# A change to a kernel

A Trainium2 kernel in raw Bass. Each change is traced through the code before it is run; then its result is given, and at the end why.

## The inputs

The reference program's inputs, by name, type and shape:

~~~text
L0_attn_x: float32 [8, 1024, 512]
L0_attn_W1: float32 [512, 3072]
L0_attn_b1: float32 [3072]
L0_attn_W2: float32 [1024, 512]
L0_attn_b2: float32 [512]
L0_attn_init_h: float32 [1024]
L0_ffn_gate_w: float32 [512, 32]
L0_ffn_shared_gate_w: float32 [512, 1024]
L0_ffn_shared_up_w: float32 [512, 1024]
L0_ffn_shared_down_w: float32 [1024, 512]
L0_ffn_routed_gate_w: float32 [32, 512, 1024]
L0_ffn_routed_up_w: float32 [32, 512, 1024]
L0_ffn_routed_down_w: float32 [32, 1024, 512]
~~~

## The kernel

This version passes the check below. Parts that the changes do not touch are left out, as marked.

~~~python
from contextlib import ExitStack
import concourse.bass as bass
from concourse import mybir
ALU = mybir.AluOpType
ACT = mybir.ActivationFunctionType
F32 = mybir.dt.float32
F32R = mybir.dt.float32r
BF16 = mybir.dt.bfloat16
I32 = mybir.dt.int32
U32 = mybir.dt.uint32
AX_X = mybir.AxisListType.X
P = 128
CHUNK = 512
TILES = CHUNK // P
# ... lines 15 to 18 left out
class Shapes:
    def __init__(self, x, W1, gate_w, sgw):
        self.B, self.S, self.D = x.shape
        self.T = self.B * self.S
        self.KD = self.D // P
        self.DIN = W1.shape[1] // 3
        self.NB = self.DIN // P
        self.E = gate_w.shape[1]
        self.I = sgw.shape[1]
        self.NI = self.I // P
        self.NCH = self.T // CHUNK
        self.NT = self.T // P
        self.NU = self.T // UNIT + self.E * SIZES[0]
        self.MOST = (self.T - 1) // PIECE
        self.ROWS = self.NU * UNIT // P + 1
class Kit:
    def __init__(self, nc, ctx):
        self.nc, self.ctx, self.sems = nc, ctx, []
        ctx.callback(self.clear)
# ... lines 38 to 41 left out
    def sb(self, name, shape, dt=F32):
        return self.ctx.enter_context(self.nc.sbuf_tensor(name, shape, dt))
    def ps(self, name, shape, dt=F32):
        return self.ctx.enter_context(self.nc.psum_tensor(name, shape, dt))
    def sem(self, name):
        self.sems.append(self.nc.alloc_semaphore(name))
        return self.sems[-1]
def settle(eng, settled):
    eng.sem_inc(settled, 1)
def matmul_pairs(pe, out, w, x, start, stop):
    pe.matmul(out, w[0], x[0], start=start, stop=False)
    pe.matmul(out, w[0], x[1], start=False, stop=False)
    return pe.matmul(out, w[1], x[0], start=False, stop=stop)
def round_hi(act, hi, raw, done):
    act.activation(hi, raw, ACT.Copy).then_inc(done, 1)
def leave_lo(eng, lo, raw, hi, done):
    eng.tensor_tensor(lo, raw, hi, ALU.subtract).then_inc(done, 1)
def at_least(eng, sem, value):
    if not isinstance(value, int) or value > 0:
        eng.wait_ge(sem, value)
# ... lines 62 to 72 stand in the diff
        self.early_w2 = [e[:, 3] for e in early]
    def hi(self, kb):
        return self.w1[0][:, (kb + self.NB - EARLY) % self.NB]
    def lo(self, kb):
        return self.w1[1][:, kb]
# ... lines 78 to 84 stand in the diff
    x_v = x.rearrange("b s d -> (b s) d").rearrange("(c q p) d -> c p q d", q=TILES, p=P)
    xs_v = xs_dram.rearrange("(c q p) d -> c p q d", q=TILES, p=P)
    ss_t = ss_dram.rearrange("(t p) d -> t p d", p=P)
    with ExitStack() as ctx:
        k = Kit(nc, ctx)
        gup = [k.sb(f"gu_{h}", [P, 2, KD, I], F32R) for h in ("hi", "lo")]
        dnp = [k.sb(f"dn_{h}", [P, NI, D], F32R) for h in ("hi", "lo")]
        rt = k.sb("router", [P, KD, 2, E], F32R)
        QC = I // TILES
        y = k.sb("y_sb", [P, 2, D])
        assert 2 * D == KD * QC
        raw = [y[:].rearrange("p q d -> p (q d)"), k.sb("raw_weights", [P, KD * QC])[:]]
        HALF = TILES // 2
        xq = raw[1].rearrange("p (q d) -> p q d", q=HALF)
        order, parts = [], {}
        def part(key, hi_lo, src):
            stage = raw[len(order) % 2][:, 0:src.shape[1] * src.shape[2]]
            parts[key] = (hi_lo, src, stage.rearrange("p (a b) -> p a b", a=src.shape[1]))
            order.append(key)
# ... lines 104 to 114 left out
        x_in = k.sb("x_in", [P, 2, TILES, D])
        xn = k.sb("xn", [P, TILES, D])
# ... lines 117 to 133 left out
        assert len(pieces) <= 4 and N <= TILES * D
# ... lines 135 to 139 left out
        before = k.sb("before", [P, P], BF16)
# ... lines 141 to 155 left out
        psY = [k.ps(f"psY{i}", [P, D]) for i in range(2)]
# ... lines 157 to 159 left out
        def turned(c, q):
            if isinstance(c, int) and c == 0 and q > 0:
                return (psG[0], psG[1], psU[0])[q - 1][:].rearrange("p (k t) -> p k t", k=KD)
            return psT[:]
        def late(c):
            return not (isinstance(c, int) and c < 2)
        def by_quarter(row):
            return row.rearrange("p (k a i) -> p a k i", k=KD, a=KD)
        def turned_quarters(q):
            return xn[:, q].rearrange("p (r k j) -> p k r j", r=KD, k=KD)
        def by_block(cols):
            return cols.rearrange("p k (r j) -> p k r j", r=KD)
        def by_expert(c):
            if isinstance(c, int) and c == 0:
                return onehot[0:2 * E].rearrange("p t e -> p (t e)")[:, N - 2 * CHUNK:N].bitcast(F32)
            return h[0:2 * E, 0]
        def turned_after(c, b):
            after = (2, 3, 5, 6)
            return after.index(b) if b in after else None
        assert KD == TILES and D == KD * P and P == KD * 32
        x0_loaded = [k.sem(f"x0_loaded{q}") for q in range(TILES - 1)]
# ... lines 181 to 187 stand in the diff
        std_done = k.sem("std_done")
        r0_done = k.sem("r0_done")
        newton = k.sem("newton")
        xn_done = k.sem("xn_done")
        xpose_done = k.sem("xpose_done")
        quarters_loaded = [k.sem(f"quarters_loaded{n}") for n in range(2)]
        quarters_turned = k.sem("quarters_turned")
        xhi_done = k.sem("xhi_done")
        xlo_done = k.sem("xlo_done")
        logits_mm = k.sem("logits_mm")
        by_expert_done = k.sem("by_expert_done")
        by_token_done = k.sem("by_token_done")
        logits_done = k.sem("logits_done")
        top_done = k.sem("top_done")
        topi_done = k.sem("topi_done")
        topf_done = k.sem("topf_done")
        onehot_done = k.sem("onehot_done")
        score_done = k.sem("score_done")
# ... lines 206 to 211 left out
        small = k.sem("small_loaded")
# ... lines 213 to 225 left out
        y_copied = k.sem("y_copied")
        early_loaded = [k.sem(f"early_loaded{n}") for n in range(EARLY)]
# ... lines 228 to 230 left out
        def chunks(eng, one):
            for j in range(2):
                one(j, j, 0, True, NCH > 2)
            if NCH > 4:
                with eng.Fori(1, NCH // 2 - 1) as it:
                    for j in range(2):
                        one(it * 2 + j, j, it, True, True)
            it = NCH // 2 - 1
# ... lines 239 to 244 left out
        def weights(c, b, split):
            if isinstance(c, int) and c == 0:
# ... lines 247 to 252 left out
        def _(sp):
# ... lines 254 to 256 left out
            def store_xT(c, j, it):
                sp.wait_ge(xlo_done, (c + 1) * TILES)
                sp.dma_start(xT_dram[c], xT[j][:].bitcast(F32)).then_inc(xT_stored[j], 16)
            def quarters(c, n):
                if n == 0:
                    sp.wait_ge(xn_done, (c + 1) * TILES)
                    sp.wait_ge(w_lo, len(order))
                at_least(sp, quarters_turned, (c - 2) * TILES + n * HALF)
                for a in range(KD):
                    for r in range(KD):
                        dst = xq[a * 32:(a + 1) * 32].rearrange("p q (r n) -> p q r n", r=KD)[:, :, r]
                        sp.dma_start(dst, xn[r * 32:(r + 1) * 32, n * HALF:(n + 1) * HALF, a * P:(a + 1) * P])\
                            .then_inc(quarters_loaded[n], 16)
            def store_xs(c, j, it):
                sp.wait_ge(xs_done, (c + 1) * TILES)
                sp.dma_start(xs_v[c], x_in[:, j]).then_inc(xs_stored, 16)
            def begin_recurrence():
                sp.wait_ge(u_mm, NCH * NI)
                for n in range(EARLY):
# ... lines 276 to 282 stand in the diff
                if more2 and not (isinstance(c, int) and c == 0):
                    load(*nxt2(c, j, it))
                if more and late(c + 1):
                    quarters(c + 1, 1)
                if more:
                    store_xT(*nxt(c, j, it))
                if not more:
                    begin_recurrence()
                for q in range(TILES):
                    if q == TILES // 2 and more:
                        store_xs(*nxt(c, j, it))
                    sp.wait_ge(y_copied, c * TILES + q + 1)
                    sp.dma_start(ss_t[c * TILES + q][:, 0:D], y[:, q % 2]).then_inc(y_stored[q % 2], 16)
            for q in range(TILES):
                sp.dma_start(x_in[:, 0, q], x_v[0][:, q]).then_inc((x0_loaded + x_loaded[0:1])[q], 16)
            for n, key in enumerate(order):
                at_least(sp, w_lo, n - 1)
                sp.dma_start(parts[key][2], parts[key][1]).then_inc(w_loaded[key], 16)
                if n == 1:
                    load(1, 1, 0)
            store_xT(0, 0, 0)
            store_xs(0, 0, 0)
            if NCH > 2:
                load(2, 0, 1)
            sp.wait_ge(sort_const, 4)
            for s0, s1 in ((0, P), (P, z.ROWS)):
                sp.dma_start(tok_dram[s0 * P:s1 * P].rearrange("(s p) a -> s (p a)", p=P),
                             fill[0:s1 - s0]).then_inc(filled, 16)
            sp.dma_start(b1s[:], b1.rearrange("(g p) -> p g", p=P),
                         allow_slow_non_contiguous=True).then_inc(small, 16)
            sp.dma_start(i0[:], init_h.rearrange("(g p) -> p g", p=P),
# ... lines 314 to 324 stand in the diff
                      allow_small_or_imprecise_dtypes=True).then_inc(const_done, 1)
            pool.memset(eps[:], EPS).then_inc(const_done, 1)
            pool.memset(ident[:], 0.0).then_inc(const_done, 1)
            pool.wait_ge(const_done, 3)
            pool.affine_select(out=ident[:], in_=ident[:], compare_op=ALU.not_equal, fill=1.0, base=0,
                               pattern=[[-1, P]], channel_multiplier=1).then_inc(const_done, 1)
            def prep(c, j, it):
                pool.wait_ge(r0_done, c + 1)
                settle(pool, settled)
                pool.tensor_scalar(vr[:], mv[:, j, :, 1], EPS, None, ALU.add).then_inc(newton, 1)
                pool.wait_ge(newton, c * 5 + 1)
                pool.tensor_tensor(vrr[:], vr[:], r0[:], ALU.mult).then_inc(newton, 1)
                pool.wait_ge(newton, c * 5 + 2)
                pool.tensor_tensor(half[:], vrr[:], r0[:], ALU.mult).then_inc(newton, 1)
                pool.wait_ge(newton, c * 5 + 3)
                settle(pool, settled)
                pool.tensor_scalar(vr[:], half[:], -0.5, 1.5, ALU.mult, ALU.add).then_inc(newton, 1)
                pool.wait_ge(newton, c * 5 + 4)
                at_least(pool, xn_done, (c - 1) * TILES)
# ... lines 344 to 365 left out
            pool.iota(token[:], [[P, NT]], base=0, channel_multiplier=1).then_inc(sort_const, 1)
# ... lines 367 to 373 left out
        def _(act):
# ... lines 375 to 404 left out
            def one(c, j, it, more, more2):
                for b in range(NI):
# ... lines 407 to 415 left out
                    if b == 2 and isinstance(c, int) and c == 0:
# ... lines 417 to 420 left out
                for q in range(TILES):
                    act.wait_ge(y_mm, c * TILES + q + 1)
                    at_least(act, y_stored[q % 2], (c * (TILES // 2) + q // 2) * 16)
                    act.activation(y[:, q % 2], psY[q % 2][:], ACT.Copy).then_inc(y_copied, 1)
                    if more and q == 0:
                        scores(*nxt(c, j, it))
                    if not more and q < EARLY:
                        act.wait_ge(early_loaded[q], 16 * (KD + 1))
                        round_hi(act, begin.hi(q), begin.early_w1[q], early_hi)
# ... lines 430 to 440 left out
        def _(dve):
# ... lines 442 to 446 left out
            def stats_of(c, j, it, q):
                if isinstance(c, int) and c == 0:
# ... lines 449 to 526 left out
            def counts(n):
                t0, t1 = pieces[n]
                dve.wait_ge(piece_mm, n + 1)
                dve.tensor_copy(tot[:, :, t0:t1], psY[n % 2][:, 0:(t1 - t0) * E].rearrange("p (t e) -> p e t", e=E))\
                    .then_inc(piece_read, 1)
            def candidates(n):
                t0, t1 = pieces[n]
                dve.wait_ge(piece_mm, len(pieces) + n + 1)
                dve.tensor_tensor(cand[:, t0:t1], psY[n % 2][:, 0:(t1 - t0) * E].rearrange("p (t e) -> p t e", e=E),
                                  base[:, :, t0:t1].rearrange("p e t -> p t e"), ALU.add).then_inc(piece_read, 1)
            def sort(b):
                if b == 0:
                    dve.wait_ge(xs_stored, 16 * NCH)
# ... lines 540 to 546 left out
                elif b == 4:
# ... lines 548 to 552 left out
                    link(dve.tensor_copy(plan[:, FULL], full_i[:]))
                    link(dve.tensor_scalar(plan[:, FULL], plan[:, FULL], 171.0, None, ALU.mult))
                    link(dve.tensor_copy(full_i[:], plan[:, FULL]))
                    link(dve.tensor_single_scalar(full_i[:], full_i[:], 9, ALU.arith_shift_right))
                elif b == 5:
                    link(dve.tensor_copy(plan[:, FULL], full_i[:]))
                    link(dve.scalar_tensor_tensor(count[:], plan[:, FULL], -float(PIECE), count[:], ALU.mult, ALU.add))
                    link(dve.tensor_copy(count_i[:], count[:]))
                    link(dve.tensor_single_scalar(last_i[:], count_i[:], UNIT.bit_length() - 1, ALU.arith_shift_right))
                    link(dve.tensor_copy(plan[:, LAST], last_i[:]))
                    link(dve.tensor_scalar(plan[:, LAST], plan[:, LAST], 1.0, float(SIZES[0]), ALU.add, ALU.max))
                    for size, wanted in zip(SIZES[1:], SIZES):
                        for n in range(wanted + 1, size):
                            link(dve.scalar_tensor_tensor(plan[:, LAST], plan[:, LAST], float(n), plan[:, LAST],
                                                          ALU.is_equal, ALU.add))
                    dve.tensor_scalar(amount[:, 0], plan[:, FULL], 1.0, None, ALU.add)
                    dve.scalar_tensor_tensor(amount[:, 1], plan[:, FULL], float(PIECE // UNIT), plan[:, LAST],
                                             ALU.mult, ALU.add)
                    link(dve.scalar_tensor_tensor(amount[:, 2], plan[:, LAST], float(2 * P // UNIT), plan[:, FULL],
# ... lines 572 to 575 left out
                    link(dve.tensor_tensor(plan[:, 0:3], before_next[:], amount[:], ALU.subtract))
                    link(dve.scalar_tensor_tensor(off[:], plan[:, FIRST_UNIT], float(UNIT), base[:, :, 0],
                                                  ALU.mult, ALU.subtract))
                elif b == 6:
                    link(dve.tensor_tensor(base, base, off[:].rearrange("p (e a) -> p e a", a=1).to_broadcast([P, E, NT]),
# ... lines 581 to 587 left out
            def slots():
                link(dve.tensor_tensor(cand, cand, onehot[:], ALU.mult))
                link(dve.tensor_reduce(slot_f[:], cand, AX_X, ALU.add))
                link(dve.tensor_copy(slot[:], slot_f[:]))
            def one(c, j, it, more, more2):
                for b in range(NI):
# ... lines 594 to 598 left out
                    if b == 2 and isinstance(c, int) and c == 0:
# ... lines 600 to 605 left out
                    if isinstance(c, int) and c == 0:
# ... lines 607 to 610 left out
                    if more2 and b >= NI - TILES and not (isinstance(c, int) and c == 0):
                        stats_of(*nxt2(c, j, it), b - NI + TILES)
                h_lo(c, NI - 1)
                if more2 and isinstance(c, int) and c == 0:
# ... lines 615 to 624 left out
                if not more:
                    slots()
                    for n in range(EARLY):
                        dve.wait_ge(early_hi, n + 1)
                        leave_lo(dve, begin.lo(n), begin.early_w1[n], begin.hi(n), early_lo)
# ... lines 630 to 643 left out
        def _(pe):
            pe.wait_ge(const_done, 4)
            def transposes(c, j, it, q):
                pe.wait_ge(xn_done, c * TILES + q + 1)
                if not (isinstance(c, int) and c == 0):
# ... lines 649 to 669 left out
            def sort(b):
                cols = onehot[:].rearrange("p t e -> p (t e)")
                for w, b0, n0 in ((ones, 0, 0), (before, 5, len(pieces))):
                    here = range(2 * (b - b0), min(2 * (b - b0) + 2, len(pieces))) if b0 <= b < b0 + 2 else ()
                    for n in here:
                        t0, t1 = pieces[n]
                        if n0 + n == 0:
                            pe.wait_ge(sort_const, 5)
                            pe.wait_ge(onehot_done, NT)
                            pe.wait_ge(y_copied, (NCH - 1) * TILES)
                        at_least(pe, piece_read, n0 + n - 1)
                        pe.matmul(psY[n % 2][:, 0:(t1 - t0) * E], w[:], cols[:, t0 * E:t1 * E],
                                  start=True, stop=True).then_inc(piece_mm, 1)
            def one(c, j, it, more, more2):
                first = isinstance(c, int) and c == 0
                for b in range(NI):
                    cols = slice(b * P, (b + 1) * P)
                    for m, bank, done, freed in ((0, psG[b % 2], g_mm, sg_done), (1, psU[b % 2], u_mm, h_done)):
                        if first and b % 2 == 0:
# ... lines 689 to 694 left out
                    if first and b == 0:
                        router(c, j, it)
                    if first and b == 1:
# ... lines 698 to 706 left out
                for q in range(TILES):
                    sl = slice(q * P, (q + 1) * P)
                    at_least(pe, y_copied, c * TILES + q - 1)
                    for kb in range(NI):
                        if q == 0:
                            pe.wait_ge(hlo_done, c * NI + kb + 1)
                            if first and kb % 2 == 0:
                                pe.wait_ge(w_lo, order.index(("down", kb // 2)) + 1)
                        mm = matmul_pairs(pe, psY[q % 2][:], (hT[:, 0, kb, sl], hT[:, 1, kb, sl]),
                                          (dnp[0][:, kb, :], dnp[1][:, kb, :]), kb == 0, kb == NI - 1)
                    mm.then_inc(y_mm, 1)
                    if more and q == 0:
                        turn_logits(*nxt(c, j, it))
            for q in range(TILES):
                transposes(0, 0, 0, q)
            pe.wait_ge(xlo_done, TILES)
            chunks(pe, one)
def recurrence(nc, k, z, place, banks, xT, xT_dram, begin, b1s, i0, ss_dram, slot, token, tok_dram, plan,
               orders, listed, orders_done, lists_done):
    KD, NB, D, B, NCH = z.KD, z.NB, z.D, z.B, z.NCH
    assert z.E == UNIT
    CPS = z.S // CHUNK
    assert CPS == 2 and B >= 2
    UPS = CPS * NB
    SLOTS = UPS - 5
    ss_t = ss_dram.rearrange("(t p) d -> t p d", p=P)
# ... lines 733 to 741 stand in the diff
    i1 = k.sb("init_sigmoid", [P, NB])
    lf, li, gh, df, pa, qb, hs = (place(name, [P, CHUNK], 128 + 2 * n) for n, name in enumerate(
        ("log_f", "log_i", "g_h", "log_ratio", "pa", "qb", "hs")))
    b2all = place("b2all", [P, D], 142)
    hT = place("rhT", [P, 2, CHUNK], 146, F32R)
    y = place("ry", [P, TILES, D], 182)
    numbers = k.sb("numbers", [UNIT, 2])
    last_place = k.sb("last_place", [UNIT, z.E])
    less = k.sb("less", [UNIT, z.E])
    matches = k.sb("matches", [UNIT, 4, z.E])
    by_piece = k.sb("by_piece", [UNIT, 4, UNIT])
    spare = place("raw_spare", [P, TILES, D], 190)
    assert KD * 3 * P <= 3 * D and TILES == 4
    raw1 = [r[:, 0:3].rearrange("p q d -> p (q d)")[:, 0:KD * 3 * P].rearrange("p (k g n) -> p k g n", k=KD, g=3)
            for r in (y, spare)]
    raw2 = [r[:, 3] for r in (y, spare)]
    gate, psY = banks[0:4], banks[4:8]
    rows_set = k.sem("rows_set")
    init_done = k.sem("init_done")
    consts = k.sem("consts")
    f_mm, i_mm, h_mm, out_mm = (k.sem(f"rec_{n}") for n in ("f_mm", "i_mm", "h_mm", "out_mm"))
    sf_done, si_done, sh_done = (k.sem(f"rec_sigmoid_{n}") for n in "fih")
    lnf_done, lni_done = (k.sem(f"rec_ln_{n}") for n in "fi")
    logf_done, logi_done = (k.sem(f"rec_log_sigmoid_{n}") for n in "fi")
    df_done = k.sem("rec_log_ratio")
    a_done, b_done = k.sem("rec_a"), k.sem("rec_b")
    g_done, bg_done = k.sem("rec_g"), k.sem("rec_bg")
    scan_done, state_done = k.sem("rec_scan"), k.sem("rec_state")
    hi_done, lo_done = k.sem("rec_h_hi"), k.sem("rec_h_lo")
# ... lines 771 to 777 stand in the diff
    w1_loaded = [k.sem(f"w1_loaded{j}") for j in range(2)]
    w2_loaded = [k.sem(f"w2_loaded{j}") for j in range(2)]
    w1_hi, w1_lo, w2_hi, w2_lo = (k.sem(n) for n in ("w1_hi", "w1_lo", "w2_hi", "w2_lo"))
    def bias(g, kb):
        return b1s[:, g * NB + kb:g * NB + kb + 1]
    def bank(n, g):
        return gate[(3 * n + g) % 4]
    def sequences(eng, body):
        body(0, 0, True)
        with eng.Fori(1, B) as seq:
            body(seq * UPS, seq, False)
    def sync(sp, after_first, before_last_two, before_last):
        def load_weights(kb):
            j = kb % 2
            if kb >= EARLY + 2:
                sp.wait_ge(w2_lo, kb - 1)
            for kk in range(KD):
                sp.dma_start(raw1[j][:, kk], begin.raw(kb)[:, kk]).then_inc(w1_loaded[j], 16)
            sp.dma_start(raw2[j], begin.w2v[:, kb, :]).then_inc(w2_loaded[j], 16)
        def load(c, j):
            sp.wait_ge(h_mm, (c - 1) * NB)
            sp.dma_start(xT[j][:].bitcast(F32), xT_dram[c - CPS]).then_inc(xT_loaded[j], 16)
        def store(c, place):
# ... lines 801 to 807 stand in the diff
        after_first(sp)
        store(1, (B - 1) * CPS + 1)
        if B > 2:
            with sp.Fori(1, B - 1) as seq:
                c0 = seq * CPS
                load(c0 + 1, 1)
                store(c0, c0 - CPS)
                load(c0 + 2, 0)
                store(c0 + 1, c0 + 1 - CPS)
        c0 = (B - 1) * CPS
        load(c0 + 1, 1)
        before_last_two(sp)
        store(c0, c0 - CPS)
# ... lines 821 to 827 stand in the diff
        pool.memset(by_piece[:], 0.0).then_inc(rows_set, 1)
        def tail(U, kb):
            pool.wait_ge(scan_done, U + 1)
            settle(pool, settled)
            pool.tensor_copy(state[:, kb:kb + 1], hs[:, CHUNK - 1:CHUNK]).then_inc(state_done, 1)
        def body(u0, seq, first):
            for n in range(UPS):
                U, kb = u0 + n, n % NB
                if first and n < SLOTS:
                    for t in range(n * z.NT // SLOTS, (n + 1) * z.NT // SLOTS):
                        pool.indirect_dma_start(
                            out=tok_dram, out_offset=bass.IndirectOffsetOnAxis(ap=slot[:, t:t + 1], axis=0),
                            in_=token[:, t:t + 1], in_offset=None).then_inc(table_written, 16)
                tail(U, kb)
        body(0, 0, True)
        after_first(pool)
        with pool.Fori(1, B) as seq:
            body(seq * UPS, seq, False)
# ... lines 846 to 852 stand in the diff
            act.activation(hT[:, 0, :], hs[:], ACT.Copy).then_inc(hi_done, 1)
        def hi(kb):
            j, n = kb % 2, (kb - EARLY) // 2 + 1
            act.wait_ge(w1_loaded[j], n * 16 * KD)
            if kb > EARLY:
                act.wait_ge(w2_lo, EARLY)
            round_hi(act, begin.hi(kb), raw1[j], w1_hi)
            act.wait_ge(w2_loaded[j], n * 16)
            round_hi(act, w2[0][:, kb, :], raw2[j], w2_hi)
        for kb in range(EARLY):
            round_hi(act, w2[0][:, kb, :], begin.early_w2[kb], w2_hi)
        def body(u0, seq, first):
            act.preload_act_table_set(SIGMOID_SET)
            for n in range(UPS):
                U, kb = u0 + n, n % NB
                act.wait_ge(f_mm, U + 1)
                act.wait_ge(df_done, U)
                act.activation(lf[:], bank(n, 0)[:], ACT.Sigmoid, bias=bias(GF, kb)).then_inc(sf_done, 1)
                if not (first and n == 0):
                    split(U - 1)
                act.wait_ge(i_mm, U + 1)
                act.activation(li[:], bank(n, 1)[:], ACT.Sigmoid, bias=bias(GI, kb)).then_inc(si_done, 1)
                act.wait_ge(sf_done, U + 1)
                act.activation(lf[:], lf[:], ACT.Ln, bias=tiny[:, 0:1]).then_inc(lnf_done, 1)
                act.wait_ge(si_done, U + 1)
# ... lines 878 to 883 stand in the diff
                act.activation(qb[:], df[:], ACT.Sigmoid).then_inc(b_done, 1)
                act.activation(pa[:], df[:], ACT.Sigmoid, scale=-1.0).then_inc(a_done, 1)
                if first and n + EARLY < NB:
                    hi(n + EARLY)
                if isinstance(seq, int) and seq == B - 1 and n == UPS - 5:
                    in_last(act)
        body(0, 0, True)
        with act.Fori(1, B - 1) as seq:
            body(seq * UPS, seq, False)
        body((B - 1) * UPS, B - 1, False)
        split(B * UPS - 1)
    def vector(dve, after_lists, in_last, after_last):
        dve.tensor_scalar(bh5[:], b1s[:, GH * NB:(GH + 1) * NB], 0.5, None, ALU.add).then_inc(consts, 1)
        dve.wait_ge(init_done, 1)
        dve.scalar_tensor_tensor(start[:], i0[:], 0.5, i1[:], ALU.add, ALU.max).then_inc(consts, 1)
        def scan(U, n):
            kb = n % NB
            dve.wait_ge(b_done, U + 1)
            dve.wait_ge(g_done, U + 1)
            dve.tensor_tensor(qb[:], qb[:], gh[:], ALU.mult).then_inc(bg_done, 1)
            dve.wait_ge(bg_done, U + 1)
            dve.wait_ge(a_done, U + 1)
            dve.wait_ge(state_done, U)
            dve.wait_ge(hi_done, U)
            dve.wait_ge(lo_done, U)
            first = start if n < NB else state
            dve.tensor_tensor_scan(hs[:], pa[:], qb[:], first[:, kb:kb + 1], ALU.mult, ALU.add)\
                .then_inc(scan_done, 1)
        def split(U):
# ... lines 913 to 918 stand in the diff
                else:
                    dve.wait_ge(out_mm, (c + 1) * NB)
                dve.wait_ge(y_stored[q], c * 16)
                dve.tensor_tensor(y[:, q], psY[q][:], b2all[:], ALU.add).then_inc(y_done, 1)
        def lo(kb):
            j = kb % 2
            dve.wait_ge(w1_hi, kb - EARLY + 1)
# ... lines 926 to 934 stand in the diff
        dve.tensor_copy(orders[:], plan[0:1]).then_inc(orders_done, 1)
        steps = [0]
        def listing(ins):
            steps[0] += 1
# ... lines 939 to 945 stand in the diff
            for h in range(2):
                dve.tensor_scalar(matches[:, h, 1:z.E], plan[0:UNIT, FIRST_PIECE, 1:z.E], numbers[:, h:h + 1], None,
                                  ALU.is_le)
                ins = dve.scalar_tensor_tensor(matches[:, 2 + h], last_place[:], numbers[:, h:h + 1], less[:],
                                               ALU.is_equal, ALU.mult)
            listing(ins)
            listing(dve.tensor_reduce(by_piece[:, :, 0], matches[:], AX_X, ALU.add))
            listing(dve.tensor_scalar(by_piece[:, 2:4, 0], by_piece[:, 2:4, 0], -1.0, float(SIZES[-1]),
                                      ALU.mult, ALU.add))
            listing(dve.transpose(matches[:].rearrange("p h e -> p (h e)"), by_piece[:].rearrange("p h e -> p (h e)")))
            for m in range(2):
                dve.tensor_copy(listed[:, m], matches[0:1, 2 * m:2 * m + 2].rearrange("p h e -> p (h e)"))\
                    .then_inc(lists_done, 1)
        def body(u0, seq, first):
            for n in range(UPS):
                U, kb = u0 + n, n % NB
                lag = not (first and n == 0)
                if lag:
                    scan(U - 1, (n - 1) % UPS)
                    split(U - 1)
                    if first and n - 1 + EARLY < NB:
                        lo(n - 1 + EARLY)
# ... lines 968 to 977 left out
                dve.tensor_tensor(df[:], li[:], lf[:], ALU.subtract).then_inc(df_done, 1)
                dve.wait_ge(sh_done, U + 1)
                dve.scalar_tensor_tensor(gh[:], bank(n, 2)[:], bh5[:, kb:kb + 1], gh[:], ALU.add, ALU.max)\
                    .then_inc(g_done, 1)
                if kb == 0 and lag:
                    output(seq * CPS + n // NB - 1)
                if first and n == NB:
                    list_pieces()
                if first and n == UPS - 1:
                    after_lists(dve)
                if isinstance(seq, int) and seq == B - 1 and n == UPS - 4:
                    in_last(dve)
        body(0, 0, True)
        with dve.Fori(1, B - 1) as seq:
            body(seq * UPS, seq, False)
        body((B - 1) * UPS, B - 1, False)
        scan(B * UPS - 1, UPS - 1)
        split(B * UPS - 1)
# ... lines 996 to 1008 stand in the diff
                pe.wait_ge(y_done, c * TILES)
            for q in range(TILES):
                for w in w2:
                    pe.matmul(psY[q][:], hT[:, 0, q * P:(q + 1) * P], w[:, kb, :],
                              start=kb == 0 and w is w2[0], stop=False)
            pe.wait_ge(lo_done, U + 1)
            for q in range(TILES):
                mm = pe.matmul(psY[q][:], hT[:, 1, q * P:(q + 1) * P], w2[0][:, kb, :],
                               start=False, stop=kb == NB - 1)
                if kb == NB - 1 and q < TILES - 1:
                    mm.then_inc(y_mm, 1)
            mm.then_inc(out_mm, 1)
        def gate_mm(n, g, third, j, done):
            kb = n % NB
            for kk in range(KD):
                mm = matmul_pairs(pe, bank(n, g)[:], (begin.hi(kb)[:, kk, third], begin.lo(kb)[:, kk, third]),
                                  (xT[j][:, 0, kk, :], xT[j][:, 1, kk, :]), kk == 0, kk == KD - 1)
            mm.then_inc(done, 1)
        def body(u0, seq, first):
            for n in range(UPS):
                U, kb, j = u0 + n, n % NB, n // NB
                if kb == 0:
                    at_least(pe, xT_loaded[j], seq * 16)
                if first and EARLY <= n < NB:
                    pe.wait_ge(w1_lo, n - EARLY + 1)
                if not (first and n < 2):
# ... lines 1035 to 1040 left out
                if not (first and n == 0):
                    outputs(U - 1, (n - 1) % UPS, seq * CPS + (n - 1) // NB)
        sequences(pe, body)
        before_last(pe)
        outputs(B * UPS - 1, UPS - 1, NCH - 1)
    UNITS = B * UPS
    freed = {"weights": (h_mm, UNITS), "first xT": (h_mm, UNITS - NB), "scan": (scan_done, UNITS),
             "split": (lo_done, UNITS), "state": (state_done, UNITS), "bank 0": (g_done, UNITS - 1), "bank 1": (logf_done, UNITS),
             "bank 2": (logi_done, UNITS), "bank 3": (g_done, UNITS), "table": (table_written, 16 * z.NT), "outputs": (y_done, NCH * TILES)}
    stored = [(y_stored[q], 16 * NCH) for q in range(TILES)]
    return (sync, gpsimd, scalar, vector, tensor), freed, stored
def recurrent_and_routed(nc, z, base, x, xT, xT_dram, begin, b1s, i0, slot, token, plan,
                         rgw, ruw, rdw, xs_dram, ss_dram, tok_dram, orders, listed, ident, out):
    KD, NI, D, E, T, NU = z.KD, z.NI, z.D, z.E, z.T, z.NU
# ... lines 1055 to 1065 left out
    assert NI == 8 and PARTS == 2 * RING and NU % UNIT == 0 and NU <= D
    x_rows = x.rearrange("b s d -> (b s) d")
    out_rows = out.rearrange("b s d -> (b s) d")
    with ExitStack() as ctx:
# ... lines 1070 to 1075 left out
        programs, freed, stored = recurrence(nc, k, z, place, banks, xT, xT_dram, begin, b1s, i0, ss_dram, slot,
                                             token, tok_dram, plan, orders, listed, orders_done, lists_done)
        recurrence_sync, recurrence_gpsimd, recurrence_scalar, recurrence_vector, recurrence_tensor = programs
        whi = [place(f"whi{q}", [P, 4, 512], at, F32R) for q, at in enumerate((0, 24, 32, 40, 48, 56))]
        wlo = [place(f"wlo{q}", [P, 4, 512], at, F32R) for q, at in enumerate((8, 16, 64, 72, 80, 88))]
        first_raw = [place(f"first_raw{q}", [P, 4, 512], at) for q, at in enumerate((8, 16, 64, 72, 80, 88))]
        xT = place("txT", [P, 2, KD, PIECE], 96, F32R)
        raw = [place(f"raw{n}", [P, 4, 512], at) for n, at in enumerate((108, 116, 134))]
        sg = [place(f"tsg{n}", [P, PIECE], 128 + 1.5 * n) for n in range(2)]
        h = [place(f"th{n}", [P, PIECE], 131 + 1.5 * n) for n in range(2)]
        xr = [place(f"xr{g}", [P, D], 142 + 2 * g) for g in range(GROUPS)]
        yo = [place(f"yo{g}", [P, D], 148 + 2 * g) for g in range(GROUPS)]
        hT = place("thT", [P, 2, NI, PIECE], 154, F32R)
        ss = [place(f"shared_and_s{g}", [P, 2 * D], 178 + 4 * g) for g in range(GROUPS)]
        xg = [place(f"xg{g}", [P, D], 190 + 2 * g) for g in range(GROUPS)]
        places = place("places", [P, NU // UNIT, UNIT], 196, I32)
        harmless = place("harmless", [P, D], 196)
# ... lines 1093 to 1099 left out
        psG, psU, psY = banks[1:3], banks[3:5], banks[5:8]
# ... lines 1101 to 1132 left out
        def unit(u):
            return nc.s_assert_within(u, 0, NU, skip_runtime_bounds_check_because="the units of all experts are NU at most")
        def third(eng, n, there, absent):
            if isinstance(n, int):
# ... lines 1137 to 1149 left out
        def experts(eng, piece, own):
            def expert(e, split):
# ... lines 1152 to 1154 left out
                first = isinstance(e, int) and e == 0
                with eng.If(full > 0):
                    if first:
# ... lines 1158 to 1162 left out
                piece(p + full, e, n, split, full if first else None)
# ... lines 1164 to 1174 left out
        def bank_x(p, g):
            return first_turned(g) if isinstance(p, int) and p == 0 else psX
        def raw_of(q, e):
            return first_raw[q][:] if isinstance(e, int) and e == 0 else raw[q % RING][:]
# ... lines 1179 to 1190 left out
        def _(sp):
            def read_table(sp):
                sp.wait_ge(*freed["table"])
                for b in range(STEP):
                    runs = tok_dram[b * UNIT:(b + NU) * UNIT].rearrange("(j i r) a -> i j (r a)", i=UNIT, r=UNIT)
                    sp.dma_start(places[b * UNIT:(b + 1) * UNIT], runs).then_inc(places_loaded, 16)
            def first_part(sp):
                sp.wait_ge(*freed["first xT"])
# ... lines 1199 to 1231 left out
        def _(pool):
            def fetch(dst, src, at, done):
                pool.indirect_dma_start(out=dst, out_offset=None, in_=src,
                                        in_offset=bass.IndirectOffsetOnAxis(ap=at, axis=0)).then_inc(done, 16)
            def index(at, g, rows=P):
                return at[0:rows, g * STEP:g * STEP + 1]
# ... lines 1238 to 1249 left out
            def gathers(p, u, nxt):
# ... lines 1251 to 1259 left out
                for done, count in stored:
# ... lines 1261 to 1280 left out
            def scatters(p, n):
                for g in range(2):
                    scatter(p, g, P)
                if isinstance(n, int):
# ... lines 1285 to 1287 left out
            def landed(p):
# ... lines 1289 to 1292 left out
            def expert(e):
# ... lines 1294 to 1298 left out
                SIZE = MOST_UNITS
                with pool.If(full > 0):
                    with pool.Fori(0, MOST) as i:
                        with pool.If(full > i):
                            at = unit(u + i * SIZE)
                            gathers(p + i, at, unit(u + (i + 1) * SIZE))
                            targets(p + i, at, third + i)
                            scatters(p + i, SIZE)
                            landed(p + i)
                at = unit(u + full * SIZE)
                gathers(p + full, at, unit(u + full * SIZE + n))
                targets(p + full, at, third + full)
                scatters(p + full, n)
                landed(p + full)
# ... lines 1313 to 1330 left out
        def _(act):
# ... lines 1332 to 1342 left out
            def piece(p, e, n, split, full):
# ... lines 1344 to 1367 left out
                first = full is not None
                for b in range(NI):
                    silu(b)
                    if first and b == NI - 2:
                        hi(0)
                    if not first and b >= 2:
# ... lines 1374 to 1378 left out
                    if first and b in (0, 2, 4):
                        own_part(act, own, OWN[b // 2], full)
                if first:
# ... lines 1382 to 1401 left out
        def _(dve):
# ... lines 1403 to 1428 left out
            def piece(p, e, n, split, full):
                first = full is not None
# ... lines 1431 to 1440 left out
                def total(g):
# ... lines 1442 to 1444 left out
                    dve.tensor_tensor(yo[g][:], psY[g][:], ss[g][:, 0:D], ALU.add).then_inc(z_done[g], 1)
                def result(g):
                    dve.wait_ge(zs_done[g], p + 1)
                    dve.tensor_tensor(yo[g][:], yo[g][:], ss[g][:, D:2 * D], ALU.mult).then_inc(zm_done[g], 1)
# ... lines 1449 to 1451 left out
                for b in range(NI):
# ... lines 1453 to 1456 left out
                    if first and b in (0, 2, 4):
                        own_part(dve, own, OWN[b // 2], full)
                    if not first and b >= 2:
                        lo(b // 2 - 1, (b % 2,))
                if first:
# ... lines 1462 to 1488 left out
        def _(pe):
# ... lines 1490 to 1531 left out
            def down(half, g):
                q = D0 + half
                for kb in range(KH):
                    b = half * KH + kb
                    for a, w in ((0, whi), (0, wlo), (1, whi)):
                        mm = pe.matmul(psY[g][:], hT[:, a, b, g * P:(g + 1) * P], w[q][:, kb, :],
# ... lines 1538 to 1562 left out
def moe_recurrent_kernel(nc, x, W1, b1, W2, b2, init_h, gate_w, sgw, suw, sdw, rgw, ruw, rdw, out):
    z = Shapes(x, W1, gate_w, sgw)
    xT_dram = nc.dram_tensor("xT_dram", [z.NCH, P, 2, z.KD, CHUNK], F32).ap()
    xs_dram = nc.dram_tensor("xs_dram", [z.T, z.D], F32).ap()
    ss_dram = nc.dram_tensor("ss_dram", [z.T, 2 * z.D], F32).ap()
    tok_dram = nc.dram_tensor("tok_dram", [z.ROWS * P, 1], I32).ap()
    with ExitStack() as ctx:
        k = Kit(nc, ctx)
        ident = k.sb("ident", [P, P])
        b1s = k.sb("b1s", [P, 3 * z.NB])
        i0 = k.sb("init_h_by_channel", [P, z.NB])
        slot = k.sb("slot", [P, z.NT], I32)
        token = k.sb("token", [P, z.NT], I32)
        plan = k.sb("plan", [P, 5, z.E])
        orders = k.sb("orders", [1, 5, z.E], I32)
        assert z.E + z.MOST + 1 <= 2 * UNIT
        listed = k.sb("listed", [1, 2, 2 * UNIT], I32)
        base = (nc.sbuf_base + 31) // 32 * 32
        xT = [k.sb(f"xT{j}", [P, 2, z.KD, CHUNK], F32R) for j in range(2)]
        assert nc.sbuf_base == base + 32 * 1024
        def at(name, shape, kib, dt=F32):
# ... lines 1584 to 1594 stand in the diff
        "L0_ffn_gate_w", "L0_ffn_shared_gate_w", "L0_ffn_shared_up_w", "L0_ffn_shared_down_w",
        "L0_ffn_routed_gate_w", "L0_ffn_routed_up_w", "L0_ffn_routed_down_w"]
def kernel(**inputs):
    import numpy as np
    import concourse.bacc as bacc
    from concourse.bass_utils import run_bass_kernel_spmd
    nc = bacc.Bacc("TRN2", target_bir_lowering=False, num_devices=1)
    arrays, args = {}, []
    for name in _INS:
        a = np.ascontiguousarray(inputs[name])
        arrays[f"in_{name}"] = a
        args.append(nc.dram_tensor(f"in_{name}", a.shape, mybir.dt.from_np(a.dtype), kind="ExternalInput").ap())
    args.append(nc.dram_tensor("out_0", inputs["L0_attn_x"].shape, F32, kind="ExternalOutput").ap())
    moe_recurrent_kernel(nc, *args)
    r = run_bass_kernel_spmd(nc, [arrays], core_ids=[0])
    return r.results[0]["out_0"]
~~~

## The check

Each version is built for the chip and then run in the instruction-level simulator with its race detector on. The run must end, and the outputs must be finite and agree with the reference within bounds. A version can fail by a data race, a semaphore race, a deadlock, NaN or inf, wrong values, a read of memory that it has not written, or a refusal by the build. The simulator fills memory that was never written with NaN and refuses most reads of bytes that still belong to an earlier tile. The race detector takes semaphore waits and drains, with what follows from them, as order. Queue order serves between TensorE's matmuls and transposes, except in the row-tile case below; on another engine it does not order a compute instruction's write after an earlier compute instruction's read, whatever the distance. It also counts as data races, when nothing orders them, two engines on one PSUM bank and 32-partition quadrant, reads included; two matmuls from different row tiles of one tiling mode into one bank and quadrant; and two Pool instructions in which different Q7 cores both read or both write the same 16 partitions, the cores being counted from each operand's start partition. A wait on an engine's compute instruction covers its earlier compute instructions. Most reads of SBUF or PSUM bytes last written under another tensor's name are refused, padding included.

## Change 1, to the kernel above

~~~diff
--- before.py
+++ after.py
@@ -62,11 +62,11 @@
 EARLY = 3
 FIRST_PIECE, FIRST_UNIT, FIRST_THIRD, FULL, LAST = range(5)
 class Begin:
-    def __init__(self, z, W1, W2, b2, w1, early, b2row):
+    def __init__(self, z, W1, W2, b2, w1, early):
         self.w1v = W1.rearrange("(k p) n -> p k n", p=P).rearrange("p k (g n) -> p k g n", g=3)
         self.w2v = W2.rearrange("(k p) n -> p k n", p=P)
         self.b2 = b2.rearrange("(a n) -> a n", a=1)
-        self.w1, self.b2row = w1, b2row
+        self.w1 = w1
         self.NB = z.NB
         self.early_w1 = [e[:, 0:3].rearrange("p q d -> p (q d)").rearrange("p (k g n) -> p k g n", k=z.KD, g=3)
                          for e in early]
@@ -78,7 +78,7 @@
     def raw(self, kb):
         return self.w1v[:, :, :, kb * P:(kb + 1) * P]
 def shared_sweep(nc, z, x, gate_w, sgw, suw, sdw, xT, xT_dram, xs_dram, ss_dram, onehot, ident, tok_dram,
-                 slot, token, plan, b1, b1s, init_h, i0, begin):
+                 slot, token, plan, b1, b1s, init_h, i0, begin, y_stored):
     NT, T = z.NT, z.T
     N = NT * z.E
     KD, NI, E, D, I, NCH = z.KD, z.NI, z.E, z.D, z.I, z.NCH
@@ -181,7 +181,6 @@
         x_loaded = [k.sem(f"x_loaded{j}") for j in range(2)]
         xs_stored = k.sem("xs_stored")
         xT_stored = [k.sem(f"xT_stored{j}") for j in range(2)]
-        y_stored = [k.sem(f"y_stored{j}") for j in range(2)]
         stats_done = k.sem("stats_done")
         mv_done = k.sem("mv_done")
         std_first = k.sem("std_first")
@@ -276,7 +275,6 @@
                     for kk in range(KD):
                         sp.dma_start(begin.early_w1[n][:, kk], begin.raw(n)[:, kk]).then_inc(early_loaded[n], 16)
                     sp.dma_start(begin.early_w2[n], begin.w2v[:, n, :]).then_inc(early_loaded[n], 16)
-                sp.dma_start(begin.b2row[:], begin.b2).then_inc(small, 16)
             def one(c, j, it, more, more2):
                 if more and late(c + 1):
                     quarters(c + 1, 0)
@@ -314,11 +312,10 @@
                          allow_slow_non_contiguous=True).then_inc(small, 16)
             chunks(sp, one)
             sp.wait_ge(filled, 32)
-            sp.wait_ge(small, 48)
+            sp.wait_ge(small, 32)
             sp.wait_ge(xs_stored, 16 * NCH)
             for j in range(2):
                 sp.wait_ge(xT_stored[j], 16 * (NCH // 2))
-                sp.wait_ge(y_stored[j], 16 * (NCH * TILES // 2))
         @block.gpsimd
         def _(pool):
             pool.iota(iota_e[:], [[1, E]], base=0, channel_multiplier=0,
@@ -733,9 +730,8 @@
     GI, GF, GH = 2, 1, 0
     SIGMOID_SET, TINY = "sigmoid_and_others", 1e-30
     w2 = [place(f"w2_{h}", [P, NB, D], 150 + 16 * n, F32R) for n, h in enumerate(("hi", "lo"))]
-    w1, b2row = begin.w1, begin.b2row
+    w1 = begin.w1
     bh5 = k.sb("bh5", [P, NB])
-    one_row = k.sb("one_row", [1, P])
     tiny = k.sb("tiny", [P, 1])
     start = k.sb("start", [P, NB])
     state = k.sb("state", [P, NB])
@@ -771,7 +767,7 @@
     y_mm, y_done = k.sem("rec_y_mm"), k.sem("rec_y_done")
     xT_loaded = [k.sem(f"rec_xT_loaded{j}") for j in range(2)]
     y_stored = [k.sem(f"rec_y_stored{q}") for q in range(TILES)]
-    b2_mm = k.sem("b2_mm")
+    b2_loaded = k.sem("b2_loaded")
     list_step = k.sem("list_step")
     table_written = k.sem("table_written")
     settled = k.sem("settled2")
@@ -801,7 +797,9 @@
             for q in range(TILES):
                 sp.wait_ge(y_done, c * TILES + q + 1)
                 sp.dma_start(ss_t[place * TILES + q][:, D:2 * D], y[:, q]).then_inc(y_stored[q], 16)
-        for kb in range(EARLY, NB):
+        load_weights(EARLY)
+        sp.dma_start(b2all[:], begin.b2.to_broadcast([P, D])).then_inc(b2_loaded, 16)
+        for kb in range(EARLY + 1, NB):
             load_weights(kb)
         store(0, (B - 1) * CPS)
         load(2, 0)
@@ -821,7 +819,6 @@
         before_last(sp)
         store(c0 + 1, c0 + 1 - CPS)
     def gpsimd(pool, after_first):
-        pool.memset(one_row[:], 1.0).then_inc(rows_set, 1)
         pool.memset(tiny[:], TINY).then_inc(rows_set, 1)
         pool.iota(numbers[:], [[UNIT, 2]], base=0, channel_multiplier=1,
                   allow_small_or_imprecise_dtypes=True).then_inc(rows_set, 1)
@@ -846,7 +843,7 @@
     def scalar(act, in_last):
         act.preload_act_table_set(SIGMOID_SET)
         act.activation(i1[:], i0[:], ACT.Sigmoid).then_inc(init_done, 1)
-        act.wait_ge(rows_set, 2)
+        act.wait_ge(rows_set, 1)
         def split(U):
             act.wait_ge(scan_done, U + 1)
             act.wait_ge(out_mm, U)
@@ -878,6 +875,9 @@
                 act.activation(li[:], li[:], ACT.Ln, bias=tiny[:, 0:1]).then_inc(lni_done, 1)
                 act.wait_ge(h_mm, U + 1)
                 act.wait_ge(bg_done, U)
+                if first and n == 0:
+                    for landed in begin.landed:
+                        act.wait_ge(*landed)
                 act.activation(gh[:], bank(n, 2)[:], ACT.Sigmoid, bias=bias(GH, kb)).then_inc(sh_done, 1)
                 act.wait_ge(df_done, U + 1)
                 act.wait_ge(scan_done, U)
@@ -913,6 +913,8 @@
             dve.wait_ge(hi_done, U + 1)
             dve.tensor_tensor(hT[:, 1, :], hs[:], hT[:, 0, :], ALU.subtract).then_inc(lo_done, 1)
         def output(c):
+            if isinstance(c, int) and c == 0:
+                dve.wait_ge(b2_loaded, 16)
             for q in range(TILES):
                 if q < TILES - 1:
                     dve.wait_ge(y_mm, c * (TILES - 1) + q + 1)
@@ -926,9 +928,7 @@
             leave_lo(dve, begin.lo(kb), raw1[j], begin.hi(kb), w1_lo)
             dve.wait_ge(w2_hi, kb + 1)
             leave_lo(dve, w2[1][:, kb, :], raw2[j], w2[0][:, kb, :], w2_lo)
-        dve.wait_ge(b2_mm, 1)
-        dve.tensor_copy(b2all[:], psY[0][:]).then_inc(consts, 1)
-        dve.wait_ge(consts, 3)
+        dve.wait_ge(consts, 2)
         for kb in range(EARLY):
             dve.wait_ge(w2_hi, kb + 1)
             leave_lo(dve, w2[1][:, kb, :], begin.early_w2[kb], w2[0][:, kb, :], w2_lo)
@@ -939,7 +939,7 @@
             ins.then_inc(list_step, 1)
             dve.wait_ge(list_step, steps[0])
         def list_pieces():
-            dve.wait_ge(rows_set, 4)
+            dve.wait_ge(rows_set, 3)
             dve.tensor_tensor(last_place[:], plan[0:UNIT, FIRST_PIECE], plan[0:UNIT, FULL], ALU.add)
             dve.memset(matches[:, 0:2, 0:1], 0.0)
             listing(dve.tensor_scalar(less[:], plan[0:UNIT, LAST], -1.0, float(SIZES[-1]), ALU.mult, ALU.add))
@@ -996,13 +996,9 @@
         after_last(dve)
         output(NCH - 1)
     def tensor(pe, before_last):
-        pe.wait_ge(rows_set, 1)
-        pe.matmul(psY[0][:], one_row[:], b2row[:], start=True, stop=True).then_inc(b2_mm, 1)
         def outputs(U, n, c):
             kb = n % NB
             pe.wait_ge(hi_done, U + 1)
-            if isinstance(U, int) and U == 0:
-                pe.wait_ge(consts, 3)
             if isinstance(U, int) and U < NB:
                 pe.wait_ge(w2_lo, U + 1)
             if kb == 0:
@@ -1584,11 +1580,12 @@
             return nc.alloc_sbuf_tensor_at(name, shape, dt, offset=base + kib * 1024)
         w1 = [at(f"w1_{h}", [P, z.NB, z.KD, 3, P], 32 + 48 * n, F32R) for n, h in enumerate(("hi", "lo"))]
         early = [at(f"early_raw{n}", [P, 4, z.D], 38 + 8 * n) for n in range(EARLY)]
-        b2row = at("b2row", [1, z.D], 98)
-        begin = Begin(z, W1, W2, b2, w1, early, b2row)
+        begin = Begin(z, W1, W2, b2, w1, early)
+        y_stored = [k.sem(f"y_stored{j}") for j in range(2)]
+        begin.landed = [(stored, 16 * (z.NCH * TILES // 2)) for stored in y_stored]
         with nc.sbuf_tensor("onehot", [P, z.NT, z.E], BF16) as onehot:
             shared_sweep(nc, z, x, gate_w, sgw, suw, sdw, xT, xT_dram, xs_dram, ss_dram, onehot, ident,
-                         tok_dram, slot, token, plan, b1, b1s, init_h, i0, begin)
+                         tok_dram, slot, token, plan, b1, b1s, init_h, i0, begin, y_stored)
         recurrent_and_routed(nc, z, base, x, xT, xT_dram, begin, b1s, i0, slot, token, plan,
                              rgw, ruw, rdw, xs_dram, ss_dram, tok_dram, orders, listed, ident, out)
 _INS = ["L0_attn_x", "L0_attn_W1", "L0_attn_b1", "L0_attn_W2", "L0_attn_b2", "L0_attn_init_h",
~~~

### Trace

1. The diff, in order:
   - `Begin`: loses `b2row`.
   - `shared_sweep`: takes `y_stored` as an argument and no longer makes the two semaphores.
   - `begin_recurrence`: no longer loads `b2row`.
   - SP end of the sweep: `small` target goes from 48 to 32, and both `y_stored` waits are removed.
   - Recurrence set-up: `b2row`, `one_row` and `b2_mm` are removed, `b2_loaded` is added.
   - `sync`: `load_weights(EARLY)`, then a broadcast DMA into `b2all`, then the other weights.
   - Pool: `one_row` memset is removed. ScalarE: `rows_set` wait goes from 2 to 1.
   - ScalarE: `begin.landed` waits are added before the first `gh` activation.
   - VectorE: `output(0)` waits for `b2_loaded`, the copy of `psY[0]` is removed, `consts` goes from 3 to 2, `rows_set` from 4 to 3.
   - TensorE: the bias matmul and the `consts` wait are removed.
   - Top level: `y_stored` is made in the outer `Kit`, and `begin.landed` is filled.

2. Small counts. `small` gets 16 each from `b1s` and `i0`, and formerly 16 from `b2row`: 32 now. `rows_set` gets increments from `tiny`, `numbers` and `by_piece`: 3. ScalarE needs only `tiny`, the first increment, so 1 matches. `consts` gets increments from `bh5` and `start`: 2. These agree.

3. Bias. The source `begin.b2` is [1, D], broadcast to [P, D], and a DMA source may repeat. The destination is `b2all`, 142 to 144 KiB, F32. First read: `dve.tensor_tensor(y[:, q], psY[q][:], b2all[:], ALU.add)` in `output`. Output 0 is called with integer `c` from the unrolled first body, where `dve.wait_ge(b2_loaded, 16)` runs. One DMA increments this semaphore, to 16, so the wait means the data landed. Later outputs follow on the same engine. Closed.

4. PSUM. The removed matmul wrote `psY[0]` and the removed copy read it; TensorE's `consts` wait protected that read. With both gone, the first `outputs` starts with `start=kb == 0 and w is w2[0]`. Nothing in the changed lines uses the bank earlier. Closed.

5. The moved waits need addresses, so the shapes come first. `KD == TILES` gives D = 512, and NI = 8 gives I = 1024. The table fill splits rows as (0, P) and (P, ROWS), `NU <= D`, and ROWS = NU·UNIT/128 + 1. With UNIT = 32 = E, matching the 32-row transpose, ROWS above 128 forces NU = 512. The old `b2row` at 98 to 100 KiB was loaded while the down weights were still in use, so it had to lie inside `gu_lo`. That needs `onehot` to take 4 KiB: NT·32·2 = 4096, NT = 64, T = 8192, NCH = 16, B = 8. The assertion N <= 2048 holds exactly.

6. Layout of the sweep in KiB from `base`: `xT0`, `xT1` 0 to 32; `onehot` 32 to 36; `gu_hi`, `gu_lo` (2·4·1024·4 = 32 KiB each) 36 to 100; `dn_hi`, `dn_lo` (8·512·4 = 16 KiB each) 100 to 132; `router` (4·2·32·4 = 1024 bytes) 132 to 133; `y_sb` (2·512·4 = 4 KiB) 133 to 137. Slot 0 is 133 to 135, slot 1 is 135 to 137.

7. Who overwrites `y_sb` in the recurrence? The seven places start at 128 + 2n: `log_f` 128, `log_i` 130, `g_h` 132 to 134, `log_ratio` (`df`) 134 to 136, `pa` 136 to 138, `qb` 138, `hs` 140. So `gh` meets slot 0, `df` meets both slots, and `pa` meets slot 1.

8. Which stores are in flight? `sp.dma_start(ss_t[...][:, 0:D], y[:, q % 2])` reads `y_sb`. ScalarE's waits in the sweep are `(c * 2 + q // 2) * 16`. First: c=0, q=0: 0. Middle: c=8, q=2: 17·16 = 272. Last: c=15, q=2 or 3: 31·16 = 496. Each slot gets 32 stores, 512 in all, so of the waits on `y_stored` only the removed SP waits or `landed` (16·32 = 512) cover the last store of each slot, tiles 62 and 63.

9. Do SP's other final waits cover them? They are on `filled`, `small`, `xs_stored` and `xT_stored`, raised by other DMAs. The Trainium skill's page "DMA: Bandwidth & Descriptors" states that completion is not FIFO per issuing engine and that only the completion semaphore gives order. A join of engines at the end of the sweep orders the issue of those stores, not their reads. They are not covered.

10. ScalarE, U = 0: Sigmoid to `lf`, Sigmoid to `li`, Ln on `lf`, Ln on `li`, `h_mm` wait, `bg_done` wait at 0, the two landed waits at 512, then `gh`. Writes before the landed waits are in 128 to 132, the old `dn_lo`. `gh` and, later in the queue, `qb` and `pa` come after them. Is `pa` covered? Yes, by the same waits.

11. Is `df` covered too? VectorE writes it: `dve.tensor_tensor(df[:], li[:], lf[:], ALU.subtract).then_inc(df_done, 1)`. Its inputs come from the Ln results, which ScalarE makes before its landed waits. The printed `dve.wait_ge(sh_done, U + 1)`, the first signal from ScalarE that follows the landed waits, stands after the `df` write. ScalarE's `df_done` wait for U + 1 also comes after `gh`. Before U = 0, VectorE waits on `init_done`, `consts` and `w2_hi` for the early blocks, all raised before `gh`.

12. Could the left-out lines before `df` close it? They are unchanged by the diff, and in the earlier version the recurrence had no access to the sweep's `y_stored`. The only landed waits are the added ones on ScalarE, and nothing ScalarE does for U = 0 after them is needed for the inputs of `df`. The question of step 11 stays open: a write at 134 to 136 KiB is unordered with the DMA reads of tiles 62 (134 to 135) and 63 (135 to 136).

13. Remaining places. The moved semaphores live in the outer `Kit`, so the sweep's exit does not clear them before ScalarE's wait. `b2all` at 142 lies in the old `x_in` (141 to 157 if it follows `raw_weights` directly); its last stores are covered by the retained `xs_stored` wait. `w2` and the raw weights get no new early writer beyond the unchanged ones.

14. Weighing. The bias path and counts hold. The deferred store completion guards `gh`, `qb` and `pa`, but the first `df` write on VectorE bypasses it. For a VectorE write against a DMA's read the detector takes only semaphore waits and drains, with what follows from them, as order, so it should report the `df` write against the last `y_sb` stores on every schedule. In time the stores may well finish first, so wrong values are less likely than the reported race. The forecast is a data race in SBUF.

Verdict before the run: it fails with a data race (chance of passing: 10 in 100).

### Result

The version failed with a data race.

~~~text
RaceCondition: Single-core race (core 0)
WRITE(log_ratio_4313) without proper synchronization with prior op READ(y_sb) that updates y_stored0 to 512, but this WRITE only waited on y_stored0 >= 496. The prior op is SDMA packets on HWDGE queue of SP (qSPDynamicHW) engines 0,1,2,3,4,5,6,7,8,9,10,11,12,13,14,15 (#593 on engine 0).
Prior Instruction I-428 :  SP DMACopy wait:S[y_copied]>=63 out=[dt.float32@ss_dram_set+8126464:[[1024, 128], [1, 512]]] in=[dt.float32@y_sb_set:[[1024, 128], [1, 512]]] queue=qSPDynamicHW mode=Copy oob_is_err=True cce_op=AluOpType.bypass single_packet=False ant_dge_precooked=True  update:S[y_stored0]+=16
Current Instruction I-7581 : DVE TensorTensor wait:S[rec_b]>=0 out=[dt.float32@log_ratio_4313_set:[[512, 128], [1, 512]]] in=[dt.float32@log_i_4311_set:[[512, 128], [1, 512]], dt.float32@log_f_4310_set:[[512, 128], [1, 512]]] op=AluOpType.subtract  update:S[rec_log_ratio]++1
~~~

## Trying a fix

Step 11 found it. `log_ratio` is `df`; the earlier read is the store of tile 62 (`y_copied` 63), which raises `y_stored0` to 512. The 496 is ScalarE's sweep wait for that tile. VectorE itself needs both landed waits before its first `df` write, slot 1 included.

~~~diff
--- before.py
+++ after.py
@@ -976,4 +976,7 @@
                 dve.wait_ge(a_done, U)
                 dve.wait_ge(b_done, U)
+                if first and n == 0:
+                    for landed in begin.landed:
+                        dve.wait_ge(*landed)
                 dve.tensor_tensor(df[:], li[:], lf[:], ALU.subtract).then_inc(df_done, 1)
                 dve.wait_ge(sh_done, U + 1)
~~~

Both 512 waits now stand before the first `df` write, and ScalarE keeps its own for `gh`, `qb` and `pa`. The stores are issued before the sweep ends and need nothing from the recurrence, so no deadlock follows. No count or space changes. The remaining risk is another writer over 133 to 137 KiB, or a fault around `b2all`, that this race hid; the printed places show none. Chance of passing: 86 in 100.

The patched version passed the check.

The pass confirms the order before the first `df` write; the patched version was not run on a chip. It cures the fault, and the retained ScalarE wait on `y_stored0` is needed for `gh`. "VectorE itself needs both landed waits" is too strong: ScalarE could take them before its Ln of `li`, which likely feeds `df` through a left-out wait.

## Why change 1 failed

The rule comes from the message: an engine's write must be ordered after a DMA's read, here by a wait on the full count of that DMA's semaphore. SP's `sp.wait_ge(y_stored[j], 16 * (NCH * TILES // 2))` supplied it before the recurrence began, and the join at the end of the sweep, which is not printed, passed it to every engine.

The Trainium skill's "DMA: Bandwidth & Descriptors" says only the full increment shows that data landed, so the order is missing on a chip too.

The trace in hindsight. The forecast of the trace was right, for the reported cause. Steps 10 and 11 decided it and hold: the landed waits stand behind both Ln activations, and nothing orders the first `df` write after them. Steps 9 and 12 leaned on an unprinted join and on left-out lines before `df`; step 5 inferred the shapes. The result settles them for slot 0: the DRAM offset 8126464 is 62·128·1024, tile 62. The overlap with slot 1 in step 7 is not named by the message. The patched version orders it as well, since VectorE waits on both semaphores.

To carry over. When a completion wait is moved from a phase boundary into one engine's stream, list every tensor of the next phase that overlaps the DMA's source, and check that each first writer, on other engines too, has its own wait, follows the moved wait in its engine's stream, or depends on something issued after the moved wait.
